# A change to a kernel

A Trainium2 kernel in raw Bass. Each change is traced through the code before it is run; then its result is given, and at the end why.

## The inputs

From the reference program:

~~~python
kernel_name = 'mk_dlrm_tower_d1_rec_r8_2e50d0'
~~~

The reference program's inputs, by name, type and shape:

~~~text
dense_ctx: float32 [2048, 16]
ids: int32 [2048, 27]
tbl_0: float32 [1250, 128]
tbl_1: float32 [12500, 128]
tbl_2: float32 [1000, 128]
tbl_3: float32 [1000, 128]
tbl_4: float32 [1250, 128]
tbl_5: float32 [1250, 128]
tbl_6: float32 [1000, 128]
tbl_7: float32 [1000, 128]
tbl_8: float32 [1000, 128]
tbl_9: float32 [125000, 128]
tbl_10: float32 [12500, 128]
tbl_11: float32 [12500, 128]
tbl_12: float32 [1000, 128]
tbl_13: float32 [12500, 128]
tbl_14: float32 [1250, 128]
tbl_15: float32 [12500, 128]
tbl_16: float32 [1000, 128]
tbl_17: float32 [1250, 128]
tbl_18: float32 [1250, 128]
tbl_19: float32 [1000, 128]
tbl_20: float32 [12500, 128]
tbl_21: float32 [1250, 128]
tbl_22: float32 [1000, 128]
tbl_23: float32 [12500, 128]
tbl_24: float32 [1000, 128]
tbl_25: float32 [12500, 128]
tbl_26: float32 [1000, 128]
W_top1: float32 [367, 512]
b_top1: float32 [512]
W_top2: float32 [512, 256]
b_top2: float32 [256]
W_top3: float32 [256, 1]
~~~

## The kernel

This version passes the check below. Lines that stand in the diff are not repeated here, as marked.

~~~python
import concourse.bass as bass
from concourse import mybir
from contextlib import ExitStack
P = 128
BATCH, D = 2048, 128
FEATURES = 27
DENSE = 16
# ... lines 8 to 13 stand in the diff
TILES = BLK // P
NT = BATCH // P
QUAD = 4
NQ = BLK // QUAD
PAD = P // QUAD
VOCAB = 1000
CHUNKS = 8
VP = VOCAB // CHUNKS
PART = 2
# ... lines 23 to 37 stand in the diff
H1, H2 = 512, 256
M1, M2 = H1 // P, H2 // P
MLP_STEPS = M1 + M2 + 1
MLP_FREED = M2 + 1
STRIDE = FEATURES + 1
KMAX = 13
I_CHUNKS = [(0, 9), (9, 18), (18, 26)]
DENSE_HALF = DENSE // 2
DENSE_AT = 9 * KMAX
# ... lines 47 to 60 stand in the diff
    ACT = mybir.ActivationFunctionType
    dots_dram = nc.dram_tensor("dots_dram", (BLOCKS, P, FEATURES * NQ), f32).ap()
    with ExitStack() as ctx:
        def sb(name, shape, dt):
            return ctx.enter_context(nc.sbuf_tensor(name, shape, dt))
        def pb(name, shape):
            return ctx.enter_context(nc.psum_tensor(name, shape, f32))
        def sem(name):
            return ctx.enter_context(nc.semaphore(name))
# ... lines 70 to 77 stand in the diff
        zT = sb("zT", [P, 3, BLK], f32)
        z_hi = sb("z_hi", [P, 3, BLK], f32r)
        z_lo = sb("z_lo", [P, 3, BLK], f32r)
        w1_hi = sb("w1_hi", [P, 3, H1], f32r)
        w1_lo = sb("w1_lo", [P, 3, H1], f32r)
        w2_hi = sb("w2_hi", [P, M1, H2], f32r)
        w2_lo = sb("w2_lo", [P, M1, H2], f32r)
        w3_sb = sb("w3_sb", [P, M2], f32)
        b2_sb = sb("b2_sb", [P, M2], f32)
        h1_hi = sb("h1_hi", [P, M1, BLK], f32r)
        h1_lo = sb("h1_lo", [P, M1, BLK], f32r)
        h2 = sb("h2", [P, M2, BLK], f32)
        ident = sb("ident", [P, P], f32)
        cmp_i = sb("cmp_i", [P, CHUNKS], i32)
        cmp = sb("cmp", [P, CHUNKS], f32)
        STAGES = 7
        staged = [emb[0:VP, 1, k * CHUNKS * D:(k + 1) * CHUNKS * D] for k in range(STAGES)]
        w1_staged = dots[:, 1, 0:3 * H1].rearrange("p (c n) -> p c n", c=3)
        w2_staged = [zT[:, c, :] for c in range(3)] + [h2[:, 0, :]]
        samples = [emb[:, k, :].rearrange("p (b s) -> p b s", s=SLOT) for k in range(2)]
        y_sb = h2[0:1, 0, :]
        tile_ps = pb("tile_ps", [P, 2, 512])
        onehot_ps = pb("onehot_ps", [P, 2, 512])
        dots_ps = pb("dots_ps", [P, 2, 512])
        mlp_ps = pb("mlp_ps", [P, 2, 512])
        idx_in = sem("idx_in")
        table_in = [sem(f"table_in{f}") for f in range(NO)]
        idb_in = [sem(f"idb_in{k}") for k in range(IDB_RING)]
        w1_in = sem("w1_in")
        weights_in = sem("weights_in")
        gathered = [sem(f"gathered{k}") for k in range(RING)]
        ident_zeroed = sem("ident_zeroed")
        ident_ready = sem("ident_ready")
        cmp_iota = sem("cmp_iota")
        cmp_ready = sem("cmp_ready")
        hi_ready = sem("hi_ready")
        lo_ready = sem("lo_ready")
        dots_ps_zero = sem("dots_ps_zero")
        mask_ready = sem("mask_ready")
        mask_used = sem("mask_used")
        tile_ps_full = sem("tile_ps_full")
        tile_ps_empty = sem("tile_ps_empty")
        onehot_ps_empty = sem("onehot_ps_empty")
        dots_ps_full = sem("dots_ps_full")
        dots_ps_empty = sem("dots_ps_empty")
# ... lines 123 to 129 stand in the diff
        z_hi_ready = sem("z_hi_ready")
        z_split = sem("z_split")
        w1_hi_ready = sem("w1_hi_ready")
        w1_lo_ready = sem("w1_lo_ready")
        w2_hi_ready = sem("w2_hi_ready")
        w2_lo_ready = sem("w2_lo_ready")
        ones_ready = sem("ones_ready")
        h1_hi_ready = sem("h1_hi_ready")
        h1_split = sem("h1_split")
        y_out = sem("y_out")
        block = ctx.enter_context(nc.Block())
        LAST = BLOCKS - 1
# ... lines 142 to 148 stand in the diff
                             ids_onehot[f:f + 1, b * BLK:(b + 1) * BLK].broadcast_to([P, BLK])
                             ).then_inc(idb_in[n % IDB_RING], 16)
            def load_table(f):
                if f >= STAGES:
                    sp.wait_ge(lo_ready, f - STAGES + 1)
                for a, z in ((0, 112), (112, VP)):
                    sp.dma_start(staged[f % STAGES][a:z, :],
                                 tables[ONEHOT[f]].rearrange("(p c) d -> p (c d)", c=CHUNKS)[a:z, :]
                                 ).then_inc(table_in[f], 16)
            def load_weights():
                row = 0
                for c, rows_in in enumerate(K_ROWS[:2] + [BIAS_AT]):
                    sp.dma_start(w1_staged[0:rows_in, c, :], w1[row:row + rows_in, :]).then_inc(w1_in, 16)
                    row += rows_in
                sp.dma_start(w1_staged[BIAS_AT:BIAS_AT + 1, 2, :], b1).then_inc(w1_in, 16)
                for c in range(M1):
                    sp.dma_start(w2_staged[c], w2[c * P:(c + 1) * P, :]).then_inc(weights_in, 16)
                sp.dma_start(w3_sb[:, :], w3).then_inc(weights_in, 16)
                sp.dma_start(b2_sb[:, :], b2).then_inc(weights_in, 16)
            def load_dense(b):
                if b == 0:
                    sp.wait_ge(ones_ready, 1)
                else:
                    sp.wait_ge(z_split, 3 * b)
                sp.dma_start(zT[DENSE_AT:DENSE_AT + DENSE_HALF, 0:2, :],
                             dense[:, b * BLK:(b + 1) * BLK].rearrange("(c p) x -> p c x", c=2)
                             ).then_inc(dense_in, 16)
            def store_dots(b, at, src, ng, landed):
                for s in range(QUAD):
                    dst = bass.AP(dots_dram.tensor, b * P * FEATURES * NQ + at + s * ng,
                                  [[FEATURES * QUAD * ng, PAD], [QUAD * ng, FEATURES], [1, ng]])
                    sp.dma_start(dst, src[PAD * s:PAD * (s + 1), :].rearrange("p (j g) -> p j g", g=ng)
                                 ).then_inc(landed, 16)
            def load_z(b, at, cols, ng, arrived):
                row, first = QUAD * ng, b * P * FEATURES * NQ + at
                for c, (a, z) in enumerate(I_CHUNKS):
                    src = bass.AP(dots_dram.tensor, first + (STRIDE * a + 1) * row,
                                  [[row, KMAX], [STRIDE * row, z - a], [1, row]])
                    sp.dma_start(zT[0:(z - a) * KMAX, c, cols], src).then_inc(arrived[c], 16)
                src = bass.AP(dots_dram.tensor, first + (KMAX + 1) * row, [[STRIDE * row, 13], [1, row]])
                sp.dma_start(zT[FAR_AT:FAR_AT + 13, 2, cols], src).then_inc(arrived[2], 16)
            def store_y(b):
                sp.wait_ge(mlp_ps_empty, MLP_FREED * (b + 1))
                sp.dma_start(y[0:1, b * BLK:(b + 1) * BLK], y_sb).then_inc(y_out, 16)
            sp.dma_start(idx[:, :], ids_gather).then_inc(idx_in, 16)
# ... lines 194 to 243 stand in the diff
        def _(pool):
            nc.gpsimd.iota(cmp_i[:, :], pattern=[[1, CHUNKS]], base=0, channel_multiplier=CHUNKS
                           ).then_inc(cmp_iota, 1)
            nc.gpsimd.memset(ident[:, :], 0.0).then_inc(ident_zeroed, 1)
            pool.wait_ge(ident_zeroed, 1)
            nc.gpsimd.affine_select(out=ident[:, :], in_=ident[:, :], compare_op=ALU.not_equal, fill=1.0,
                                    base=0, pattern=[[-1, P]], channel_multiplier=1).then_inc(ident_ready, 1)
# ... lines 251 to 264 stand in the diff
            def split_hi(f):
                act.wait_ge(table_in[f], 32)
# ... lines 267 to 286 stand in the diff
                if u == 0 and b == 1:
                    act.wait_ge(w1_lo_ready, 1)
                if u == 0 and b >= 2:
                    act.wait_ge(dots_out[b % 2], 16 * QUAD * (b // 2))
                if b < LAST:
                    dst = dots[:, b % 2, :].rearrange("p (j g) -> p j g", g=NQ)
                    at = u * UNIT_Q
                else:
                    q = u // UNITS_TILE
                    dst = dots[:, b % 2, :].rearrange("p (q j g) -> p q j g", q=TILES, j=FEATURES)[:, q]
                    at = u % UNITS_TILE * UNIT_Q
                nc.scalar.copy(dst[:, :, at:at + UNIT_Q],
                               dots_ps[:, u % 2, 0:UNIT_Q * FEATURES].rearrange("p (c j) -> p j c", c=UNIT_Q)
                               ).then_inc(dots_ps_empty, 1)
            def relu1(b, k):
                act.wait_ge(mlp_ps_full, MLP_STEPS * b + 2 * k + 2)
                nc.scalar.activation(h1_hi[:, 2 * k:2 * k + 2, :].rearrange("p m b -> p (m b)"),
                                     mlp_ps[:, k, :], ACT.Relu).then_inc(h1_hi_ready, 1)
            def relu2(b):
                if b > 0:
                    act.wait_ge(y_out, 16 * b)
                for m in range(M2):
                    act.wait_ge(mlp_ps_full, MLP_STEPS * b + M1 + m + 1)
                    nc.scalar.activation(h2[:, m, :], mlp_ps[:, m, 0:BLK], ACT.Relu, bias=b2_sb[:, m:m + 1]
                                         ).then_inc(mlp_ps_empty, 1)
            def empty_y(b):
                act.wait_ge(mlp_ps_full, MLP_STEPS * (b + 1))
                if b < LAST:
                    dst = y_sb.rearrange("p (g s) -> p g s", s=QUAD)
                    src = mlp_ps[0:1, 0, 0:BLK].rearrange("p (s g) -> p g s", s=QUAD)
                else:
                    dst = y_sb.rearrange("p (q g s) -> p q g s", q=TILES, s=QUAD)
                    src = mlp_ps[0:1, 0, 0:BLK].rearrange("p (q s g) -> p q g s", q=TILES, s=QUAD)
                nc.scalar.copy(dst, src).then_inc(mlp_ps_empty, 1)
            def split_w1_hi():
                act.wait_ge(w1_in, 16 * 4)
                for c in range(3):
                    moved = nc.scalar.copy(w1_hi[0:K_ROWS[c], c, :], w1_staged[0:K_ROWS[c], c, :])
                moved.then_inc(w1_hi_ready, 1)
            def split_w2_hi():
                act.wait_ge(weights_in, 16 * (M1 + 2))
                for c in range(M1):
                    moved = nc.scalar.copy(w2_hi[:, c, :], w2_staged[c])
# ... lines 330 to 384 stand in the diff
                    tab_lo[0:VP, f, :, :].rearrange("p c d -> p (c d)"), staged[f % STAGES],
                    tab_hi[0:VP, f, :, :].rearrange("p c d -> p (c d)").bitcast(f32),
                    ALU.subtract).then_inc(lo_ready, 1)
            def split_w1_lo():
                dve.wait_ge(w1_hi_ready, 1)
                for c in range(3):
                    made = nc.vector.tensor_tensor(w1_lo[0:K_ROWS[c], c, :], w1_staged[0:K_ROWS[c], c, :],
                                                   w1_hi[0:K_ROWS[c], c, :].bitcast(f32), ALU.subtract)
                made.then_inc(w1_lo_ready, 1)
            def split_w2_lo():
                dve.wait_ge(w2_hi_ready, 1)
                for c in range(M1):
                    made = nc.vector.tensor_tensor(w2_lo[:, c, :], w2_staged[c],
                                                   w2_hi[:, c, :].bitcast(f32), ALU.subtract)
# ... lines 399 to 417 stand in the diff
                nc.vector.scalar_tensor_tensor(lo, mlp_ps[:, k, :], 0.0, hi.bitcast(f32), ALU.max,
                                               ALU.subtract).then_inc(h1_split, 1)
            dve.wait_ge(cmp_iota, 1)
# ... lines 421 to 475 stand in the diff
            def dot_unit(b, u):
                n = UNITS * b + u
# ... lines 478 to 485 stand in the diff
                        done = nc.tensor.matmul(
                            dots_ps[PAD * s:PAD * s + FEATURES, u % 2, i * FEATURES:(i + 1) * FEATURES],
                            sample, sample, start=True, stop=True)
                done.then_inc(dots_ps_full, 1)
            def product(out, w_hi, w_lo, x_hi, x_lo, first, last):
# ... lines 491 to 510 stand in the diff
                for m in range(M2):
                    for c in range(M1):
                        if m == 0 and c % 2 == 0:
                            pe.wait_ge(h1_split, M1 // 2 * b + c // 2 + 1)
                        cols = slice(m * P, (m + 1) * P)
                        done = product(mlp_ps[:, m, 0:BLK], w2_hi[:, c, cols], w2_lo[:, c, cols],
                                       h1_hi[:, c, :], h1_lo[:, c, :], c == 0, c == M1 - 1)
                    done.then_inc(mlp_ps_full, 1)
            def layer3(b):
                if b == 0:
                    pe.wait_ge(weights_in, 16 * (M1 + 2))
                for c in range(M2):
                    pe.wait_ge(mlp_ps_empty, MLP_FREED * b + c + 1)
                    done = nc.tensor.matmul(mlp_ps[0:1, 0, 0:BLK], w3_sb[:, c:c + 1], h2[:, c, :],
# ... lines 525 to 558 stand in the diff
def layer1_rows():
    pairs = FEATURES * (FEATURES - 1) // 2
    def pair(row):
        return pair_column(SLOTS[row // FEATURES], SLOTS[row % FEATURES])
    order = []
    for c, (a, z) in enumerate(I_CHUNKS):
        order += [pair(STRIDE * i + k) for k in range(1, KMAX + 1) for i in range(a, z)]
        if c < 2:
            order += [pairs + c * DENSE_HALF + i for i in range(DENSE_HALF)]
    order += [pair(STRIDE * i + KMAX + 1) for i in range(13)]
    return order
def kernel(**inputs):
    import numpy as _np
    import concourse.bacc as _bacc
    from concourse import mybir as _mybir
    from concourse.bass_utils import run_bass_kernel_spmd as _run
    nc = _bacc.Bacc("TRN2", target_bir_lowering=False, num_devices=1,
                    dynamic_dma_scratch_size=DMA_RING)
    ids = _np.asarray(inputs["ids"])
# ... lines 578 to 584 stand in the diff
            dense[split:].reshape(TILES, NQ // TILES, QUAD, DENSE).transpose(3, 0, 2, 1).reshape(DENSE, -1),
        ], axis=1),
        "w1": _np.asarray(inputs["W_top1"])[layer1_rows(), :],
        "b1": _np.asarray(inputs["b_top1"]).reshape(1, H1),
        "w2": _np.asarray(inputs["W_top2"]),
        "b2": _np.asarray(inputs["b_top2"]).reshape(M2, P).T,
        "w3": _np.asarray(inputs["W_top3"]).reshape(M2, P).T,
    }
    for f in range(FEATURES):
        arrays[f"tbl_{f}"] = _np.asarray(inputs[f"tbl_{f}"])
    arrays = {k: _np.ascontiguousarray(v) for k, v in arrays.items()}
    aps = {k: nc.dram_tensor(k, v.shape, _mybir.dt.from_np(v.dtype), kind="ExternalInput").ap()
           for k, v in arrays.items()}
    y = nc.dram_tensor("y", (1, BATCH), _mybir.dt.float32, kind="ExternalOutput").ap()
    build(nc, aps["ids_gather"], aps["ids_onehot"], aps["dense"], [aps[f"tbl_{f}"] for f in range(FEATURES)],
          aps["w1"], aps["b1"], aps["w2"], aps["b2"], aps["w3"], y)
    r = _run(nc, [arrays], core_ids=[0])
    return r.results[0]["y"].reshape(BATCH, 1)
~~~

## The check

Each version is built for the chip and then run in the instruction-level simulator with its race detector on. The run must end, and the outputs must be finite and agree with the reference within bounds. A version can fail by a data race, a semaphore race, a deadlock, NaN or inf, wrong values, a read of memory that it has not written, or a refusal by the build. The simulator fills memory that was never written with NaN and refuses most reads of bytes that still belong to an earlier tile. The race detector takes semaphore waits and drains, with what follows from them, as order. Queue order serves between TensorE's matmuls and transposes, except in the row-tile case below; on another engine it does not order a compute instruction's write after an earlier compute instruction's read, whatever the distance. It also counts as data races, when nothing orders them, two engines on one PSUM bank and 32-partition quadrant, reads included; two matmuls from different row tiles of one tiling mode into one bank and quadrant; and two Pool instructions in which different Q7 cores both read or both write the same 16 partitions, the cores being counted from each operand's start partition. A wait on an engine's compute instruction covers its earlier compute instructions. Most reads of SBUF or PSUM bytes last written under another tensor's name are refused, padding included.

## Change 1, to the kernel above

~~~diff
--- before.py
+++ after.py
@@ -8,6 +8,8 @@
 ONEHOT = [2, 3, 6, 7, 8, 12, 16, 19, 22, 24, 26]
 GATHERED = [f for f in range(FEATURES) if f not in ONEHOT]
 NG, NO = len(GATHERED), len(ONEHOT)
+NO_FIRST = 7
+LATE = ONEHOT[NO_FIRST:]
 DMA_RING = 4096
 BLK = 256
 BLOCKS = BATCH // BLK
@@ -23,15 +25,26 @@
 PARTS = CHUNKS // PART
 MASK_RING = 3
 IDB_RING = 4
-GROUPS = [range(a, min(a + 4, NG)) for a in range(0, NG, 4)]
-NGR = len(GROUPS)
-PAIRS_OH = [range(a, min(a + 2, NO)) for a in range(0, NO, 2)]
-NPO = len(PAIRS_OH)
+GROUP = 4
+NGR = NG // GROUP
+NGR_FIRST = NGR + len(LATE) // GROUP
 SLOTS = GATHERED + ONEHOT
 SLOT = FEATURES + 1
 RING = 5
-def ring_uses(n):
-    return sum(len(GROUPS[k % NGR]) for k in range(n % RING, n + 1, RING))
+def looked_up(b):
+    return NO if b > 0 else NO_FIRST
+def pairs(b):
+    return (looked_up(b) + 1) // 2
+def lookup(b, f):
+    return f if b == 0 else NO_FIRST + NO * (b - 1) + f
+def pair(b, v):
+    return v if b == 0 else pairs(0) + pairs(1) * (b - 1) + v
+def groups(t):
+    return NGR if t >= TILES else NGR_FIRST
+def group(t, g):
+    return NGR_FIRST * min(t, TILES) + NGR * max(t - TILES, 0) + g
+def group_slot(g):
+    return GROUP * g if g < NGR else NG + NO_FIRST
 UNIT_Q = 8
 UNITS = NQ // UNIT_Q
 UNITS_TILE = UNITS // TILES
@@ -47,14 +60,12 @@
 FAR_AT = 8 * KMAX
 BIAS_AT = FAR_AT + 13
 K_ROWS = [DENSE_AT + DENSE_HALF, DENSE_AT + DENSE_HALF, BIAS_AT + 1]
-LOOKED_UP = {0: [0, 1], 1: [2, 3], 2: [4], 3: [5, 6], 4: [7], 5: [8], 6: [9], 7: [10]}
-PAIR_AT = {0: 0, 1: 1, 3: 2, 4: 3, 6: 4, 7: 5}
-GROUP_AT = {0: 0, 1: 1, 2: 2, 3: 3}
-FIRST_GROUP_AT = {0: 0, 2: 1, 4: 2, 6: 3}
-def layer_units(b):
-    if b < BLOCKS - 1:
-        return dict(split_z=2, layer1=(4, 5), split_h1=(5, 6), layer2=6, layer3=7)
-    return dict(split_z=1, layer1=(2, 2), split_h1=(2, 2), layer2=3, layer3=3)
+PARTS_UNTIL = [6, 12, 18, 24, 29, 34, 39, NO * PARTS]
+SPLIT_Z_AT, LAYER1_AT, SPLIT_H1_AT, LAYER2_AT, LAYER3_AT = 3, (3, 4, 5, 6), (5, 7), 7, 0
+GROUPS_AT = {0: [0], 1: [1], 2: [2], 3: [3, 4]}
+FIRST_GROUPS_AT = {1: 0, 2: 1, 3: 2, 5: 3, 6: 4}
+def unit_parts(u):
+    return [(k // PARTS, k % PARTS) for k in range(PARTS_UNTIL[u - 1] if u > 0 else 0, PARTS_UNTIL[u])]
 def build(nc, ids_gather, ids_onehot, dense, tables, w1, b1, w2, b2, w3, y):
     f32, f32r, i32 = mybir.dt.float32, mybir.dt.float32r, mybir.dt.int32
     ALU = mybir.AluOpType
@@ -70,8 +81,8 @@
         tab_hi = sb("tab_hi", [P, NO, CHUNKS, D], f32r)
         tab_lo = sb("tab_lo", [P, NO, CHUNKS, D], f32r)
         emb = sb("emb", [P, 2, BLK * SLOT], f32)
-        rows = sb("rows", [P, RING, 4, D], f32)
-        idx = sb("idx", [P, NT * NG], i32)
+        rows = sb("rows", [P, RING, GROUP, D], f32)
+        idx = sb("idx", [P, group(NT, 0) * GROUP], i32)
         idb = sb("idb", [P, IDB_RING, BLK], i32)
         mask = sb("mask", [P, MASK_RING, PART, BLK], f32r)
         dots = sb("dots", [P, 2, FEATURES * NQ], f32)
@@ -123,7 +134,7 @@
         mlp_ps_full = sem("mlp_ps_full")
         mlp_ps_empty = sem("mlp_ps_empty")
         dots_out = [sem(f"dots_out{k}") for k in range(2)]
-        last_out = sem("last_out")
+        last_out = [sem(f"last_out{q}") for q in range(TILES)]
         z_in = [sem(f"z_in{c}") for c in range(3)]
         last_z_in = [sem(f"last_z_in{c}") for c in range(3)]
         dense_in = sem("dense_in")
@@ -142,7 +153,7 @@
         @block.sync
         def _(sp):
             def load_idb(b, f):
-                n = NO * b + f
+                n = lookup(b, f)
                 if n >= IDB_RING:
                     sp.wait_ge(mask_ready, PARTS * (n - IDB_RING + 1))
                 sp.dma_start(idb[:, n % IDB_RING, :],
@@ -194,50 +205,45 @@
             for f in range(IDB_RING):
                 load_idb(0, f)
                 load_table(f)
-            for f in range(IDB_RING, STAGES):
+            for f in range(IDB_RING, NO_FIRST):
                 load_table(f)
-            load_idb(0, 4)
+                load_idb(0, f)
+            for f in range(NO_FIRST, NO):
+                load_table(f)
+                load_idb(1, f - NO_FIRST)
             load_weights()
-            load_table(7)
-            load_idb(0, 5)
-            load_table(8)
-            load_idb(0, 6)
-            load_table(9)
-            load_idb(0, 7)
-            load_table(10)
-            for f in range(8, NO):
-                load_idb(0, f)
-            for f in range(IDB_RING):
-                load_idb(1, f)
             for b in range(BLOCKS):
                 if b > 0:
                     sp.wait_ge(dots_ps_empty, UNITS * b)
                     store_dots(b - 1, 0, dots[:, (b - 1) % 2, :], NQ, dots_out[(b - 1) % 2])
-                if b >= 2:
-                    store_y(b - 2)
                 if b < LAST:
                     load_idb(b + 1, 4)
-                    load_idb(b + 1, 5)
                 if b > 0:
                     load_dense(b - 1)
                     sp.wait_ge(dots_out[(b - 1) % 2], 16 * QUAD * ((b - 1) // 2 + 1))
                     load_z(b - 1, 0, slice(0, BLK), NQ, z_in)
+                if b < LAST:
+                    load_idb(b + 1, 5)
+                if b >= 2:
+                    store_y(b - 2)
                 if b < LAST:
                     for f in range(6, NO):
                         load_idb(b + 1, f)
                 if b + 2 < BLOCKS:
                     for f in range(IDB_RING):
                         load_idb(b + 2, f)
-            store_y(LAST - 1)
-            load_dense(LAST)
             half = FEATURES * NQ // TILES
             for q in range(TILES):
                 sp.wait_ge(dots_ps_empty, UNITS * LAST + UNITS_TILE * (q + 1))
                 store_dots(LAST, q * P * half, dots[:, LAST % 2, q * half:(q + 1) * half], NQ // TILES,
-                           last_out)
-                sp.wait_ge(last_out, 16 * QUAD * (q + 1))
+                           last_out[q])
+            load_dense(LAST)
+            for q in range(TILES):
+                sp.wait_ge(last_out[q], 16 * QUAD)
                 load_z(LAST, q * P * half, slice(q * P, (q + 1) * P), NQ // TILES,
                        z_in if q == 0 else last_z_in)
+            store_y(LAST - 1)
+            sp.wait_ge(y_out, 16 * LAST)
             store_y(LAST)
             sp.wait_ge(y_out, 16 * BLOCKS)
         @block.gpsimd
@@ -251,14 +257,15 @@
             pool.wait_ge(ident_ready, 1)
             pool.wait_ge(idx_in, 16)
             for t in range(NT):
-                for g, group in enumerate(GROUPS):
-                    n = NGR * t + g
+                for g in range(groups(t)):
+                    n = group(t, g)
                     if n >= RING:
                         pool.wait_ge(tile_ps_full, n - RING + 1)
-                    for i, r in enumerate(group):
+                    for i in range(GROUP):
+                        feature, at = SLOTS[group_slot(g) + i], GROUP * n + i
                         nc.gpsimd.indirect_dma_start(
-                            rows[:, n % RING, i, :], None, tables[GATHERED[r]][:, :],
-                            bass.IndirectOffsetOnAxis(idx[:, t * NG + r:t * NG + r + 1], 0)
+                            rows[:, n % RING, i, :], None, tables[feature][:, :],
+                            bass.IndirectOffsetOnAxis(idx[:, at:at + 1], 0)
                             ).then_inc(gathered[n % RING], 16)
         @block.scalar
         def _(act):
@@ -267,20 +274,18 @@
                 nc.scalar.copy(tab_hi[0:VP, f, :, :].rearrange("p c d -> p (c d)"), staged[f % STAGES]
                                ).then_inc(hi_ready, 1)
             def empty_onehot(b, v):
-                a, z = PAIRS_OH[v].start, PAIRS_OH[v].stop
-                at = NG + a
-                act.wait_ge(mask_used, PARTS * (NO * b + z))
-                nc.scalar.copy(samples[b % 2][:, :, at:at + z - a],
-                               onehot_ps[:, (NPO * b + v) % 2, 0:(z - a) * BLK].rearrange(
+                a, z = 2 * v, min(2 * v + 2, looked_up(b))
+                act.wait_ge(mask_used, PARTS * lookup(b, z))
+                nc.scalar.copy(samples[b % 2][:, :, NG + a:NG + z],
+                               onehot_ps[:, pair(b, v) % 2, 0:(z - a) * BLK].rearrange(
                                    "p (k b) -> p b k", k=z - a)
                                ).then_inc(onehot_ps_empty, 1)
             def empty_group(t, g):
-                b, q, k = t // TILES, t % TILES, len(GROUPS[g])
-                at = GROUPS[g].start
-                n = NGR * t + g
+                b, q, at = t // TILES, t % TILES, group_slot(g)
+                n = group(t, g)
                 act.wait_ge(tile_ps_full, n + 1)
-                nc.scalar.copy(samples[b % 2][:, q * P:(q + 1) * P, at:at + k],
-                               tile_ps[:, n % 2, 0:k * P].rearrange("p (k b) -> p b k", k=k)
+                nc.scalar.copy(samples[b % 2][:, q * P:(q + 1) * P, at:at + GROUP],
+                               tile_ps[:, n % 2, :].rearrange("p (k b) -> p b k", k=GROUP)
                                ).then_inc(tile_ps_empty, 1)
             def empty_dots(b, u):
                 act.wait_ge(dots_ps_full, UNITS * b + u + 1)
@@ -330,55 +335,61 @@
                 moved.then_inc(w2_hi_ready, 1)
             split_hi(0)
             split_hi(1)
-            for f in range(NO):
-                if f + 2 < NO:
-                    split_hi(f + 2)
-                if f % 2 == 1 or f == NO - 1:
+            for f in range(NO_FIRST):
+                split_hi(f + 2)
+                if f % 2 == 1 or f == NO_FIRST - 1:
                     empty_onehot(0, f // 2)
-                if f in FIRST_GROUP_AT:
-                    empty_group(0, FIRST_GROUP_AT[f])
-            act.wait_ge(lo_ready, NO)
+                if f in FIRST_GROUPS_AT:
+                    empty_group(0, FIRST_GROUPS_AT[f])
+            for f in range(NO_FIRST + 2, NO):
+                split_hi(f)
             for b in range(BLOCKS):
-                at = layer_units(b)
                 for u in range(UNITS):
-                    i, t = u % UNITS_TILE, TILES * b + u // UNITS_TILE + 1
-                    if t < NT:
-                        empty_group(t, GROUP_AT[i])
+                    t = TILES * b + u // UNITS_TILE + 1
+                    for g in GROUPS_AT[u % UNITS_TILE]:
+                        if t < NT and g < groups(t):
+                            if t == TILES and g == 0:
+                                act.wait_ge(lo_ready, NO)
+                            empty_group(t, g)
                     empty_dots(b, u)
-                    if u in PAIR_AT and b < LAST:
-                        empty_onehot(b + 1, PAIR_AT[u])
+                    if b < LAST:
+                        for f, h in unit_parts(u):
+                            if h == PARTS - 1 and (f % 2 == 1 or f == NO - 1):
+                                if b == 0 and f == 1:
+                                    act.wait_ge(lo_ready, NO)
+                                empty_onehot(b + 1, f // 2)
                     if b == 0 and u == 4:
                         split_w1_hi()
                     if b == 0 and u == 5:
                         split_w2_hi()
-                    if b > 0:
+                    if b > 1 and u == LAYER3_AT:
+                        empty_y(b - 2)
+                    if 0 < b < LAST:
                         for k in range(M1 // 2):
-                            if u == at["layer1"][k]:
+                            if u == LAYER1_AT[2 * k + 1]:
                                 relu1(b - 1, k)
-                        if u == at["layer2"]:
+                        if u == LAYER2_AT:
                             relu2(b - 1)
-                        if u == at["layer3"]:
-                            empty_y(b - 1)
-            for k in range(M1 // 2):
-                relu1(LAST, k)
-            relu2(LAST)
-            empty_y(LAST)
+            for b in (LAST - 1, LAST):
+                for k in range(M1 // 2):
+                    relu1(b, k)
+                relu2(b)
+                empty_y(b)
         @block.vector
         def _(dve):
-            def masks(b, f, parts=range(PARTS)):
-                k = NO * b + f
-                if 0 in parts:
+            def masks(b, f, h):
+                k = lookup(b, f)
+                if h == 0:
                     dve.wait_ge(idb_in[k % IDB_RING], 16 * (k // IDB_RING + 1))
-                for h in parts:
-                    n = PARTS * k + h
-                    if n >= MASK_RING:
-                        dve.wait_ge(mask_used, n - MASK_RING + 1)
-                    for c in range(PART):
-                        at = h * PART + c
-                        made = nc.vector.tensor_scalar(mask[0:VP, n % MASK_RING, c, :],
-                                                       idb[0:VP, k % IDB_RING, :],
-                                                       cmp[0:VP, at:at + 1], None, ALU.is_equal)
-                    made.then_inc(mask_ready, 1)
+                n = PARTS * k + h
+                if n >= MASK_RING:
+                    dve.wait_ge(mask_used, n - MASK_RING + 1)
+                for c in range(PART):
+                    at = h * PART + c
+                    made = nc.vector.tensor_scalar(mask[0:VP, n % MASK_RING, c, :],
+                                                   idb[0:VP, k % IDB_RING, :],
+                                                   cmp[0:VP, at:at + 1], None, ALU.is_equal)
+                made.then_inc(mask_ready, 1)
             def split_lo(f):
                 dve.wait_ge(hi_ready, f + 1)
                 nc.vector.tensor_tensor(
@@ -399,19 +410,18 @@
                 made.then_inc(w2_lo_ready, 1)
                 dve.wait_ge(w2_lo_ready, 1)
                 nc.vector.memset(zT[BIAS_AT // 32 * 32:P, 2, :], 1.0).then_inc(ones_ready, 1)
-            def split_z(b):
-                for c in range(3):
-                    if c == 0:
-                        dve.wait_ge(dense_in, 16 * (b + 1))
-                    dve.wait_ge(z_in[c], (32 if c == 2 else 16) * (b + 1))
-                    if b == LAST:
-                        dve.wait_ge(last_z_in[c], 32 if c == 2 else 16)
-                    nc.vector.tensor_copy(z_hi[0:K_ROWS[c], c, :], zT[0:K_ROWS[c], c, :]
-                                          ).then_inc(z_hi_ready, 1)
-                    dve.wait_ge(z_hi_ready, 3 * b + c + 1)
-                    nc.vector.tensor_tensor(z_lo[0:K_ROWS[c], c, :], zT[0:K_ROWS[c], c, :],
-                                            z_hi[0:K_ROWS[c], c, :].bitcast(f32), ALU.subtract
-                                            ).then_inc(z_split, 1)
+            def split_z(b, c):
+                if c == 0:
+                    dve.wait_ge(dense_in, 16 * (b + 1))
+                dve.wait_ge(z_in[c], (32 if c == 2 else 16) * (b + 1))
+                if b == LAST:
+                    dve.wait_ge(last_z_in[c], 32 if c == 2 else 16)
+                nc.vector.tensor_copy(z_hi[0:K_ROWS[c], c, :], zT[0:K_ROWS[c], c, :]
+                                      ).then_inc(z_hi_ready, 1)
+                dve.wait_ge(z_hi_ready, 3 * b + c + 1)
+                nc.vector.tensor_tensor(z_lo[0:K_ROWS[c], c, :], zT[0:K_ROWS[c], c, :],
+                                        z_hi[0:K_ROWS[c], c, :].bitcast(f32), ALU.subtract
+                                        ).then_inc(z_split, 1)
             def split_h1(b, k):
                 dve.wait_ge(h1_hi_ready, M1 // 2 * b + k + 1)
                 lo, hi = [x[:, 2 * k:2 * k + 2, :].rearrange("p m b -> p (m b)") for x in (h1_lo, h1_hi)]
@@ -421,55 +431,59 @@
             nc.vector.tensor_copy(cmp[:, :], cmp_i[:, :]).then_inc(cmp_ready, 1)
             nc.vector.memset(dots_ps[:, :, :], 0.0).then_inc(dots_ps_zero, 1)
             dve.wait_ge(cmp_ready, 1)
-            for f in range(NO):
-                masks(0, f, range(PARTS - 1))
-                split_lo(f)
-                masks(0, f, range(PARTS - 1, PARTS))
+            for f in range(NO_FIRST):
+                for h in range(PARTS):
+                    if f == 0 and h == PARTS - 1:
+                        split_lo(0)
+                    if h == PARTS - 1:
+                        split_lo(f + 1)
+                    masks(0, f, h)
             for b in range(BLOCKS):
-                at = layer_units(b)
                 for u in range(UNITS):
-                    halves = [k for k in range(M1 // 2) if b > 0 and u == at["split_h1"][k]]
                     if b < LAST:
-                        for f in LOOKED_UP[u]:
-                            masks(b + 1, f, range(PARTS - len(halves)))
-                            for k in halves:
-                                split_h1(b - 1, k)
-                            masks(b + 1, f, range(PARTS - len(halves), PARTS))
-                    else:
-                        for k in halves:
-                            split_h1(b - 1, k)
+                        for i, (f, h) in enumerate(unit_parts(u)):
+                            masks(b + 1, f, h)
+                            if b == 0 and h == PARTS - 1 and NO_FIRST + 1 + f < NO:
+                                split_lo(NO_FIRST + 1 + f)
+                            if b > 0 and u == SPLIT_Z_AT and i % 2 == 1:
+                                split_z(b - 1, i // 2)
+                            if b > 0 and i == 1 and u in SPLIT_H1_AT:
+                                split_h1(b - 1, SPLIT_H1_AT.index(u))
                     if b == 0 and u == 4:
                         split_w1_lo()
                     if b == 0 and u == 5:
                         split_w2_lo()
-                    if b > 0 and u == at["split_z"]:
-                        split_z(b - 1)
-            split_z(LAST)
-            for k in range(M1 // 2):
-                split_h1(LAST, k)
+            for b in (LAST - 1, LAST):
+                for c in range(3):
+                    split_z(b, c)
+                for k in range(M1 // 2):
+                    split_h1(b, k)
         @block.tensor
         def _(pe):
-            def onehot(b, f):
-                n = NPO * b + f // 2
-                if f % 2 == 0 and n >= 2:
+            def onehot(b, f, h):
+                n = pair(b, f // 2)
+                if f % 2 == 0 and h == 0 and n >= 2:
                     pe.wait_ge(onehot_ps_empty, n - 1)
+                if b == 0 and h == 0:
+                    pe.wait_ge(lo_ready, f + 1)
+                if b == 1 and h == 0 and f >= NO_FIRST:
+                    pe.wait_ge(lo_ready, f + 1)
                 out = onehot_ps[:, n % 2, f % 2 * BLK:(f % 2 + 1) * BLK]
-                for h in range(PARTS):
-                    k = PARTS * (NO * b + f) + h
-                    pe.wait_ge(mask_ready, k + 1)
-                    for c in range(PART):
-                        at = h * PART + c
-                        nc.tensor.matmul(out, tab_hi[0:VP, f, at, :], mask[0:VP, k % MASK_RING, c, :],
-                                         start=(at == 0), stop=False)
-                        done = nc.tensor.matmul(out, tab_lo[0:VP, f, at, :], mask[0:VP, k % MASK_RING, c, :],
-                                                start=False, stop=(at == CHUNKS - 1))
-                    done.then_inc(mask_used, 1)
+                k = PARTS * lookup(b, f) + h
+                pe.wait_ge(mask_ready, k + 1)
+                for c in range(PART):
+                    at = h * PART + c
+                    nc.tensor.matmul(out, tab_hi[0:VP, f, at, :], mask[0:VP, k % MASK_RING, c, :],
+                                     start=(at == 0), stop=False)
+                    done = nc.tensor.matmul(out, tab_lo[0:VP, f, at, :], mask[0:VP, k % MASK_RING, c, :],
+                                            start=False, stop=(at == CHUNKS - 1))
+                done.then_inc(mask_used, 1)
             def tile_group(t, g):
-                n = NGR * t + g
+                n = group(t, g)
                 if n >= 2:
                     pe.wait_ge(tile_ps_empty, n - 1)
-                pe.wait_ge(gathered[n % RING], 16 * ring_uses(n))
-                for i in range(len(GROUPS[g])):
+                pe.wait_ge(gathered[n % RING], 16 * GROUP * (n // RING + 1))
+                for i in range(GROUP):
                     done = nc.tensor.transpose(tile_ps[:, n % 2, i * P:(i + 1) * P], rows[:, n % RING, i, :],
                                                ident[:, :])
                 done.then_inc(tile_ps_full, 1)
@@ -478,8 +492,8 @@
                 if n >= 2:
                     pe.wait_ge(dots_ps_empty, n - 1)
                 if u % UNITS_TILE == 0:
-                    pe.wait_ge(tile_ps_empty, NGR * (TILES * b + u // UNITS_TILE + 1))
-                    pe.wait_ge(onehot_ps_empty, NPO * (b + 1))
+                    pe.wait_ge(tile_ps_empty, group(TILES * b + u // UNITS_TILE + 1, 0))
+                    pe.wait_ge(onehot_ps_empty, pair(b + 1, 0))
                 for i in range(UNIT_Q):
                     for s in range(QUAD):
                         sample = samples[b % 2][:, (u * UNIT_Q + i) * QUAD + s, 0:FEATURES]
@@ -491,20 +505,19 @@
                 nc.tensor.matmul(out, w_hi, x_hi, start=first, stop=False)
                 nc.tensor.matmul(out, w_lo, x_hi, start=False, stop=False)
                 return nc.tensor.matmul(out, w_hi, x_lo, start=False, stop=last)
-            def layer1(b, half):
-                if half == 0 and b > 0:
+            def layer1(b, m):
+                if m == 0 and b > 0:
                     pe.wait_ge(mlp_ps_empty, MLP_FREED * b)
-                if half == 0 and b == 0:
+                if m == 0 and b == 0:
                     pe.wait_ge(w1_lo_ready, 1)
-                for m in range(M1 // 2 * half, M1 // 2 * (half + 1)):
-                    for c in range(3):
-                        if m == 0:
-                            pe.wait_ge(z_split, 3 * b + c + 1)
-                        k, cols = K_ROWS[c], slice(m * P, (m + 1) * P)
-                        done = product(mlp_ps[:, m // 2, m % 2 * BLK:(m % 2 + 1) * BLK],
-                                       w1_hi[0:k, c, cols], w1_lo[0:k, c, cols],
-                                       z_hi[0:k, c, :], z_lo[0:k, c, :], c == 0, c == 2)
-                    done.then_inc(mlp_ps_full, 1)
+                for c in range(3):
+                    if m == 0:
+                        pe.wait_ge(z_split, 3 * b + c + 1)
+                    k, cols = K_ROWS[c], slice(m * P, (m + 1) * P)
+                    done = product(mlp_ps[:, m // 2, m % 2 * BLK:(m % 2 + 1) * BLK],
+                                   w1_hi[0:k, c, cols], w1_lo[0:k, c, cols],
+                                   z_hi[0:k, c, :], z_lo[0:k, c, :], c == 0, c == 2)
+                done.then_inc(mlp_ps_full, 1)
             def layer2(b):
                 if b == 0:
                     pe.wait_ge(w2_lo_ready, 1)
@@ -525,34 +538,34 @@
                                             start=(c == 0), stop=(c == M2 - 1))
                 done.then_inc(mlp_ps_full, 1)
             pe.wait_ge(ident_ready, 1)
-            for f in range(NO):
-                pe.wait_ge(lo_ready, f + 1)
-                onehot(0, f)
-                if f in FIRST_GROUP_AT:
-                    tile_group(0, FIRST_GROUP_AT[f])
+            for f in range(NO_FIRST):
+                for h in range(PARTS):
+                    onehot(0, f, h)
+                if f in FIRST_GROUPS_AT:
+                    tile_group(0, FIRST_GROUPS_AT[f])
             pe.wait_ge(dots_ps_zero, 1)
             for b in range(BLOCKS):
-                at = layer_units(b)
                 for u in range(UNITS):
-                    i, t = u % UNITS_TILE, TILES * b + u // UNITS_TILE + 1
-                    if t < NT:
-                        tile_group(t, GROUP_AT[i])
+                    t = TILES * b + u // UNITS_TILE + 1
+                    for g in GROUPS_AT[u % UNITS_TILE]:
+                        if t < NT and g < groups(t):
+                            tile_group(t, g)
                     dot_unit(b, u)
                     if b < LAST:
-                        for f in LOOKED_UP[u]:
-                            onehot(b + 1, f)
-                    if b > 0:
-                        for k in range(M1 // 2):
-                            if u == at["layer1"][k]:
-                                layer1(b - 1, k)
-                        if u == at["layer2"]:
+                        for f, h in unit_parts(u):
+                            onehot(b + 1, f, h)
+                    if b > 1 and u == LAYER3_AT:
+                        layer3(b - 2)
+                    if 0 < b < LAST:
+                        if u in LAYER1_AT:
+                            layer1(b - 1, LAYER1_AT.index(u))
+                        if u == LAYER2_AT:
                             layer2(b - 1)
-                        if u == at["layer3"]:
-                            layer3(b - 1)
-            for k in range(M1 // 2):
-                layer1(LAST, k)
-            layer2(LAST)
-            layer3(LAST)
+            for b in (LAST - 1, LAST):
+                for m in range(M1):
+                    layer1(b, m)
+                layer2(b)
+                layer3(b)
 def pair_column(a, c):
     i, j = min(a, c), max(a, c)
     return j * (j - 1) // 2 + i
@@ -578,7 +591,8 @@
     dense = _np.asarray(inputs["dense_ctx"])
     split = (BLOCKS - 1) * BLK
     arrays = {
-        "ids_gather": ids.reshape(NT, P, FEATURES)[:, :, GATHERED].transpose(1, 0, 2).reshape(P, -1),
+        "ids_gather": _np.stack([ids[t * P:(t + 1) * P, SLOTS[group_slot(g) + i]] for t in range(NT)
+                                 for g in range(groups(t)) for i in range(GROUP)], axis=1),
         "ids_onehot": ids[:, ONEHOT].T,
         "dense": _np.concatenate([
             dense[:split].reshape(BLOCKS - 1, NQ, QUAD, DENSE).transpose(3, 0, 2, 1).reshape(DENSE, -1),
~~~

### Trace

1. The diff in order.
- Constants: NO_FIRST = 7 and LATE (4 features); GROUP, NGR, NGR_FIRST; helper functions for lookup, pair and group numbers; PARTS_UNTIL and the unit tables.
- SBUF: `rows` keeps its size, `idx` changes width. Semaphores: `last_out` becomes two.
- SP: new order of `load_idb`, `load_table`, `store_y`, and the tail.
- Pool: gathers by `group(t, g)`.
- ACT: `empty_onehot`, `empty_group`, start loop, moved `lo_ready` waits, relu/`empty_y` placement.
- DVE: `masks` per part, `split_lo` order, `split_z` per chunk, `split_h1` places.
- PE: `onehot` per part, `tile_group` counts, `layer1` per m, `layer3` one block later.
- Host: `ids_gather` is stacked.

2. Numbers. NG = 16, NO = 11, PARTS = 4, NGR = 4, NGR_FIRST = 5, TILES = 2, NT = 16, BLOCKS = 8. `group(t,0)` is 0, 5, 10, 14, ..., 66 at t = 16. `lookup(0,7)` = 7 = `lookup(1,0)`; `lookup(1,11)` = 18 = `lookup(2,0)`. `pair(1,0)` = 4, `pair(2,0)` = 10. The numbering has no holes. `layer1_rows` defines its own `pair` and `pairs` as locals, so the new globals are not disturbed.

3. Space. `idx` grows from 256 to 264 int32, 1056 bytes. Sum: tables 90112, emb 57344, rows 10240, idx 1056, idb 4096, mask 6144, dots 13824, zT/z_hi/z_lo 9216, w1 pair 12288, w2 pair 8192, w3 and b2 16, h1 pair 8192, h2 2048, ident 512, cmp 64. Total 223344. The Trainium skill's SBUF page gives 229376 active; less DMA_RING 4096 is 225280. 1936 bytes remain, and small padding of w3, b2 does not reach that. PSUM stays at eight banks.

4. Does block 0 get all 27 slots? Pairs v = 0..3 fill slots 16..22 (v = 3: a = 6, z = 7). `group_slot(4)` = 23 fills 23..26 with SLOTS[23..26], the late features. Host column 4n+i uses the same loop order as `at = GROUP * n + i`. GROUPS_AT places groups 3 and 4 of tile 1 at unit 3; later tiles fail `g < groups(t)` for g = 4. `dot_unit(0,0)` waits `tile_ps_empty` 5 and `onehot_ps_empty` 4; `dot_unit(0,4)` waits 10. Complete.

5. Start-up cycle? ACT f=0 makes hi 2, f=1 makes hi 3, then `empty_onehot(0,0)` waits `mask_used` 8. DVE needs only `split_lo(0)`, `split_lo(1)`, `split_lo(2)` before mask 7, hence `hi_ready` 3. At f = 5, ACT `split_hi(7)` needs table 7. SP loads it after `load_idb(0,6)`, which waits `mask_ready` 12, and after `lo_ready` 1. Table 10 follows `load_idb(1,2)`, which waits `mask_ready` 24, and needs `lo_ready` 4. PE at f=4 needs one empty pair (ACT f=1), at f=6 two (ACT f=3). No cycle.

6. ACT now waits `lo_ready` 11 inside unit 1 of block 0, before pair 0 of block 1. Can DVE get there with ACT stopped? `split_lo(10)` follows `masks(1,2,3)`, n = 39, which waits `mask_used` 37, PE's `onehot(1,2,0)`. That is pair 5 and waits `onehot_ps_empty` 4, all from block 0. Before it, PE `tile_group(1,1)` is n = 6 and needs `tile_ps_empty` 5, and `dot_unit(0,1)` needs nothing from `dots_ps_empty`. `hi_ready` 11 came before ACT's main loop. idb for lookup 9 waits only `mask_ready` 24. The wait is met, with PE exactly at the last pair it may open.

7. Is the staging area in `emb[:,1]` overwritten early? Its first overwriters are `empty_onehot(1,0)` and `empty_group(2,0)`; both follow `act.wait_ge(lo_ready, NO)`. In between ACT writes only `samples[0]` in `emb`. `load_table(f)` for f ≥ 7 waits `lo_ready` f-6, after both readers of its stage. Closed.

8. PE and tables. For b=0 PE waits `lo_ready` f+1; for b=1 and f ≥ 7 it waits 8 to 11. Features 0..6 were waited for already, and lo follows hi.

9. One-hot accumulation is now split across units. Parts of one f run h = 0..3, with other banks used between; f+1 starts after f has ended. A start clears bits of its bank, not data, by the skill's PSUM page, so the first half survives. Unit 7 has parts 39..43; `onehot(b+1,10,0)` needs pair 3, emptied at unit 5. ACT then empties pairs 4 and 5. Closed.

10. idb ring. n waits `4*(n-3)` masks, the slot's last reader. In b=0 the last load is n = 21, waiting 72, the end of block 1's masks, which DVE reaches without SP's next block. In b=2, `store_y(0)` stands before `load_idb(3,6)`; it needs `empty_y(0)` from ACT b=2, u=0, which follows PE `layer3(0)` at that unit. DVE first needs f = 6 at unit 4. No cycle.

11. MLP. For b=1: `split_z(0,c)` at unit 3 among masks 18..23; PE `layer1(0,0)` comes after those one-hots. m = 1 is at unit 4, and `relu1(0,0)` there waits `mlp_ps_full` 2. `split_h1(0,0)` is at unit 5 and k = 1 at unit 7, after `relu1` at unit 6. `layer2` at unit 7 writes bank 0 after split 1 and bank 1 after split 2. `layer3(0)` moves to b=2, u=0; `layer1(1,0)` waits `mlp_ps_empty` 3, which includes `empty_y(0)`. No bank is shared unordered.

12. Could `split_z(b)` overwrite z_hi under PE's m = 3? DVE earlier ran `split_h1(b-1,1)`, whose `h1_hi_ready` follows `mlp_ps_full` of m = 3. Ordered, in the tail loop over 6 and 7 too. The `h1_hi` rewrite by `relu1` waits for the next layer1 on PE, behind the old layer2.

13. y and the tail. Iteration b=7 has `layer3(5)`, `empty_y(5)`, `store_y(5)`. `relu2(6)` waits `y_out` 96. SP stores the last dots on two semaphores of 64 each, then `load_dense(7)` waits `z_split` 21, reached by the tail's `split_z(6)`. Both `load_z` calls wait for their `last_out[q]` and come after that zT release. `store_y(6)` waits 21 frees; `relu2(7)` waits `y_out` 112. Only one y store is ever in flight, so no semaphore is ambiguous.

14. Dots and weights. `load_weights` follows the first four block 1 idb loads, and ACT's first write to `dots[:,1]` waits `w1_lo_ready`. zT receives block 0 only after `ones_ready`. Gather ring: slot reuse n waits `tile_ps_full` n-4, and PE waits 64 per use, which fits constant groups of four. Closed.

15. Weighing. No fault was found. The riskiest new access is ACT's write of block 1 samples over the table stages, together with the blocking wait in unit 1. `act.wait_ge(lo_ready, NO)` orders the write, and step 6 shows the wait is reachable. The forecast is a pass.

Verdict before the run: it passes the check (chance of passing: 90 in 100).

### Result

The version passed the check. It also gave the right result on a Trainium2 chip.

## Why change 1 passed

A near version failed with a semaphore race:

~~~text
SemaphoreRace: SP (I-362) waits for semaphore $141 last_out >= 64, which can be met by SP (I-350) (incremented it to 16), SP (I-351) (incremented it to 32), SP (I-352) (incremented it to 48), SP (I-353) (incremented it to 64) and also by SP (I-355) (incremented it to 80), SP (I-356) (incremented it to 96), SP (I-357) (incremented it to 112), SP (I-358) (incremented it to 128): on hardware the wait may pass after either.
~~~

From that version to this one:

~~~diff
--- before.py
+++ after.py
@@ -135,5 +135,5 @@
         mlp_ps_empty = sem("mlp_ps_empty")
         dots_out = [sem(f"dots_out{k}") for k in range(2)]
-        last_out = sem("last_out")
+        last_out = [sem(f"last_out{q}") for q in range(TILES)]
         z_in = [sem(f"z_in{c}") for c in range(3)]
         last_z_in = [sem(f"last_z_in{c}") for c in range(3)]
@@ -237,8 +237,8 @@
                 sp.wait_ge(dots_ps_empty, UNITS * LAST + UNITS_TILE * (q + 1))
                 store_dots(LAST, q * P * half, dots[:, LAST % 2, q * half:(q + 1) * half], NQ // TILES,
-                           last_out)
+                           last_out[q])
             load_dense(LAST)
             for q in range(TILES):
-                sp.wait_ge(last_out, 16 * QUAD * (q + 1))
+                sp.wait_ge(last_out[q], 16 * QUAD)
                 load_z(LAST, q * P * half, slice(q * P, (q + 1) * P), NQ // TILES,
                        z_in if q == 0 else last_z_in)
~~~

The version holds because each half of the last block's `dots` store now counts on its own semaphore. Change 1 issues both `store_dots(LAST, ...)` calls before the first `load_z(LAST, ...)`. Each call starts `QUAD` = 4 DMAs of 16, so each `last_out[q]` ends at 64, and `sp.wait_ge(last_out[q], 16 * QUAD)` can be met only when all four DMAs of that half have landed.

The near version kept one `last_out` with this new order. Its first wait, for 64, stood after eight DMAs. The message names I-350 to I-353 (16 to 64) and I-355 to I-358 (80 to 128) as increments that can meet it. The rule is in the message and in the Trainium skill's DMA page: engines finish independently, so two groups in flight on one semaphore can fill each other's count. `load_z` could then read `dots_dram` rows not yet written.

Before change 1 the shared semaphore was safe, since `sp.wait_ge(last_out, 16 * QUAD * (q + 1))` stood inside the same loop, ahead of the next half's stores. At a wait for 64 only four DMAs had been issued.

The trace in hindsight. The forecast was right. Step 13 decided it: "stores the last dots on two semaphores of 64 each", with both `load_z` calls behind their own wait. It does not spell out what one shared count would have allowed, and step 15 ranks another place as riskiest.

Step 6 holds, also in "PE exactly at the last pair it may open": `onehot(1,2,0)` is pair 5 and waits for 4, which pairs 0 to 3 of block 0 supply, while pair 6 would wait for 5. 

The pass settles the doubts on the `lo_ready` wait and on space.

To carry over. When DMA stores are moved so that two groups are in flight before the first group's wait, check that each group counts on its own semaphore, because a shared count can be filled by the later group.
